# A change to a kernel

A Trainium2 kernel in Tile. Each change is traced through the code before it is run; then its result is given, and at the end why.

## The inputs

From the reference program:

~~~python
kernel_name = 'mk_prb_d1_jaxref_r4_4aa810'
~~~

The reference program's inputs, by name, type and shape:

~~~text
L0_attn_hidden_states: float32 [4, 1024, 512]
L0_attn_Wq: float32 [512, 2048]
L0_attn_bq: float32 [2048]
L0_attn_Wcmp: float32 [512, 1]
L0_attn_bcmp: float32 [1]
L0_attn_Wk: float32 [512, 128]
L0_attn_bk: float32 [128]
L0_attn_Wv: float32 [512, 128]
L0_attn_bv: float32 [128]
L0_attn_Wlk: float32 [512, 2048]
L0_attn_blk: float32 [2048]
L0_attn_Wlv: float32 [512, 2048]
L0_attn_blv: float32 [2048]
L0_attn_qn_w: float32 [128]
L0_attn_kn_w: float32 [128]
L0_attn_Wo: float32 [2048, 512]
L0_attn_bo: float32 [512]
L0_ffn_input2: float32 [512, 512]
L0_ffn_scale: float32 []
L0_ffn_scale1: float32 []
~~~

## The kernel

This version passes the check below. Lines that stand in the diff are not repeated here, as marked.

~~~python
import math
from contextlib import ExitStack
import numpy as np
import concourse.bass as bass
import concourse.tile as tile
from concourse import mybir
from concourse.bass import ds, ts
from concourse.masks import make_identity
from concourse._compat import with_exitstack
F32 = mybir.dt.float32
BF16 = mybir.dt.bfloat16
U32 = mybir.dt.uint32
AF = mybir.ActivationFunctionType
ALU = mybir.AluOpType
AX = mybir.AxisListType
P = 128
D = 128
RATIO = 4
ROPE = 64
HALF = ROPE // 2
BLK = 32
NB = P // BLK
EPS_LN = 1e-5
EPS_RMS = 1e-6
NEG = -1e30
TAKEN = 3e38
TAKEN_FROM = 1e38
FP8_MIN_NORMAL = 2.0**-6
FP8_OVERFLOW = 1.1 * 2.0**119
@with_exitstack
def kernel_body(
    ctx: ExitStack,
    tc: tile.TileContext,
    hidden: bass.AP,
    Wq: bass.AP,
    bq: bass.AP,
    Wcmp: bass.AP,
    bcmp: bass.AP,
    Wk: bass.AP,
    bk: bass.AP,
    Wv: bass.AP,
    bv: bass.AP,
    Wlk: bass.AP,
    blk: bass.AP,
    Wlv: bass.AP,
    blv: bass.AP,
    qn_w: bass.AP,
    kn_w: bass.AP,
    Wo: bass.AP,
    bo: bass.AP,
    input2: bass.AP,
    scale: bass.AP,
    scale1: bass.AP,
    rope: bass.AP,
    rows: bass.AP,
    out: bass.AP,
):
    nc = tc.nc
    B, S, HID = hidden.shape
    NH = Wq.shape[1] // D
    KK = HID // P
    NCH = S // P
    NU = NH // 2
    NE = P // RATIO
    NT = B * NCH
    assert S // RATIO <= 2 * P and NU == 8 and HID == 512
    const = ctx.enter_context(tc.tile_pool(name="const", bufs=1))
    work = ctx.enter_context(tc.tile_pool(name="work", bufs=2))
    dram = ctx.enter_context(tc.tile_pool(name="dram", bufs=2, space=bass.MemoryType.DRAM))
    psum = ctx.enter_context(tc.tile_pool(name="psum", bufs=2, space=bass.MemoryType.PSUM))
# ... lines 71 to 79 stand in the diff
        xt = work.tile([P, HID], F32, tag="x", name=f"x_{t}", bufs=3)
        nc.sync.dma_start(xt, hidden[b, ts(c, P), :])
        x_tiles[t] = xt
    def load_angles(t):
        c = t % NCH
        cs = work.tile([P, ROPE], F32, tag="cs", name=f"cs_{t}")
        nc.sync.dma_start(cs, rope[ts(c, P), :])
        cse = work.tile([NE, ROPE], F32, tag="cse", name=f"cse_{t}")
        nc.sync.dma_start(
# ... lines 89 to 200 stand in the diff
            m.bitcast(U32), v.bitcast(U32), 0x7F800000, None, ALU.bitwise_and
# ... lines 202 to 241 stand in the diff
        nc.gpsimd.tensor_scalar(r, ss, mul, eps, ALU.mult, ALU.add)
        nc.gpsimd.tensor_tensor(r, r, nhalf[: ss.shape[0], 0:n], ALU.pow)
        return r
    def square_sum(acc, src, name):
        junk = work.tile([P, D], BF16, tag="junk", name=f"junk_{name}", bufs=1)
        nc.scalar.activation(junk[: src.shape[0]], src, AF.Square, accum_out=acc)
    def rotate(th, cs, nh, a, name):
        p = th.shape[0]
        a = a.rearrange("p (h t f) -> p h t f", h=nh, t=2)
        bb = work.tile([P, 4, 2, HALF], F32, tag="ropeb", name=f"rb_{name}", bufs=1)
        bb = bb[:p, 0:nh]
        x12 = th[:, :, 0:ROPE].rearrange("p h (t f) -> p h t f", t=2)
        def wide(v):
            return v.unsqueeze(1).unsqueeze(1).to_broadcast([p, nh, 2, HALF])
        nc.gpsimd.tensor_tensor(bb, x12, wide(cs[:, HALF:ROPE]), ALU.mult)
        nc.vector.tensor_tensor(a, x12, wide(cs[:, 0:HALF]), ALU.mult)
        nc.vector.tensor_tensor(x12[:, :, 0, :], a[:, :, 0, :], bb[:, :, 1, :], ALU.subtract)
        nc.vector.tensor_tensor(x12[:, :, 1, :], a[:, :, 1, :], bb[:, :, 0, :], ALU.add)
    entries = {}
    chunks = {}
    def chunk_prep(t):
        b, c = divmod(t, NCH)
        xt = x_tiles[t]
        if c == 0:
            entries[b] = (
# ... lines 267 to 290 stand in the diff
                lp[0:1, 0:P],
                wcmp_sb[:, k : k + 1],
                xnT[:, k, :],
# ... lines 294 to 302 stand in the diff
        def over_r(v):
# ... lines 304 to 318 stand in the diff
        )
        entT = work.tile([P, KK, NE], F32, tag="entT", name=f"entT_{t}", bufs=1)
        nc.vector.tensor_reduce(
            entT.rearrange("p k n -> p (k n)"),
            prod.rearrange("p k (n r) -> p (k n) r", r=RATIO),
# ... lines 324 to 343 stand in the diff
        square_sum(ess, ep[0:NE, 0:D], f"e{t}")
# ... lines 345 to 384 stand in the diff
        w = units[n]
        for i in heads:
            square_sum(w["ss"][:, i : i + 1], w["qp"][:, ts(i, D)], f"{n}_{i}")
    def spread(n):
        w = units[n]
        w["r"] = rstd_of(w["ss"], 4, 1.0 / D, EPS_RMS, f"r_{n}")
    def normalize(n):
        t, u = place(n)
        w = units[n]
        qp, r = w.pop("qp"), w["r"]
        th = work.tile([P, 4, D], F32, tag="th", name=f"th_{n}", bufs=1)
        for i in range(4):
            nc.vector.scalar_tensor_tensor(
                th[:, i, :],
                qp[:, ts(i, D)],
                r[:, i : i + 1],
                norm_w[:, i // 2, :],
                ALU.mult,
                ALU.mult,
            )
        thb = work.tile([P, NB, 2, 2 * BLK], F32, tag="thb", name=f"thb_{n}", bufs=1)
        spare = thb.rearrange("p b t x -> p (b t x)")[:, 0 : 4 * ROPE]
        rotate(th, angles[t][0], 4, spare, f"{n}")
        w["th"], w["thb"] = th, thb
    def turn_keys(n):
        w = units[n]
        th = w.pop("th").rearrange("p g (b i) -> p b g i", i=BLK)
        thb = w.pop("thb")
        nc.vector.transpose(
            thb[:, :, 0, :].rearrange("p b (i g) -> p b g i", g=2), th[:, :, 0:2, :]
        )
        nc.vector.transpose(
            thb[:, :, 1, :].rearrange("p b (g i) -> p b g i", g=2), th[:, :, 2:4, :]
        )
        turned = dram.tile([NB, NB, BLK, 4 * BLK], F32, tag="qk", name=f"qk_{n}")
        for a in range(NB):
            nc.sync.dma_start(
                turned[a].rearrange("b j x -> j b x"),
                thb[ds(a * BLK, BLK)].rearrange("p b t x -> p b (t x)"),
            )
        w["turned"] = turned
    def fetch_keys(n):
        w = units[n]
        turned = w.pop("turned").rearrange("a b j (t x) -> t (b j) a x", t=2)
        qT = work.tile([P, NB, 2 * BLK], F32, tag="qT", name=f"qT_{n}")
        lkT = work.tile([P, NB, 2 * BLK], F32, tag="lkT", name=f"lkT_{n}", bufs=NU + 2)
        nc.sync.dma_start(qT, turned[0])
        nc.sync.dma_start(lkT, turned[1])
        w["qT"], w["lkT"] = qT.rearrange("p a (i g) -> p (a i) g", g=2), lkT
    def values_of(n):
        t, u = place(n)
        xnT = chunks[t]
        vp = pp(f"vp_{n}")
        for k in range(KK):
            nc.tensor.matmul(
                vp[:, 0:256],
                xnT[:, k, :],
                wlv_sb[u][:, k, :],
                start=(k == 0),
                stop=(k == KK - 1),
            )
        units[n]["vp"] = vp
    def keep_values(n):
        w = units[n]
        lv = work.tile([P, 2, D], F32, tag="lv", name=f"lv_{n}", bufs=NU + 2)
        nc.scalar.copy(lv.rearrange("p h d -> p (h d)"), w.pop("vp")[:, 0:256])
        w["lv"] = lv
    heads = {}
    probs = [work.tile([P, 512], F32, name=f"prob_{h}", bufs=1) for h in range(2)]
    def columns(n):
        t, _ = place(n)
        c = t % NCH
        lo = 0 if c else P
        m = (c + 1) * NE
        return c, m, ds(lo, 2 * P - lo), ds(2 * P, m)
    def scores(n, h):
        t, _ = place(n)
        c, m, loc, spa = columns(n)
        w = units[n]
        qT, lkT = w["qT"], w["lkT"]
        ckT, _ = entries[t // NCH]
        sc = psum.tile([P, 512], F32, tag="sc", name=f"sc_{n}_{h}")
        q = qT[:, :, h]
        nc.tensor.matmul(sc[:, loc], ident_b, mask_b[:, loc], start=True, stop=False)
        if c:
            nc.tensor.matmul(
                blocks(sc[:, 0:P]),
                q,
                units[n - NU]["lkT"][:, :, ds(h * BLK, BLK)],
                start=False,
                stop=False,
            )
        nc.tensor.matmul(
            blocks(sc[:, P : 2 * P]), q, lkT[:, :, ds(h * BLK, BLK)], start=False, stop=True
        )
        nc.tensor.matmul(sc[:, spa], q, ckT[:, 0:m], start=True, stop=False)
        nc.tensor.matmul(
            sc[:, ds(2 * P + m - NE, NE)],
            ident_b,
            mask_b[:, 2 * P : 2 * P + NE],
            start=False,
            stop=True,
        )
        heads[n, h] = {"sc": sc}
    def weigh(n, h):
        c, m, loc, spa = columns(n)
        w = heads[n, h]
        sc = w.pop("sc")
        top = work.tile([P, 8], F32, tag="top", name=f"top_{n}_{h}")
        neg = work.tile([P, 2], F32, tag="neg", name=f"neg_{n}_{h}")
        tot = work.tile([P, 2], F32, tag="tot", name=f"tot_{n}_{h}", bufs=3)
        taken = work.tile([P, 2 * P], BF16, tag="taken", name=f"taken_{n}_{h}")
        prob = probs[h]
        if n % (NU * NCH) == 0:
            nc.gpsimd.memset(prob[:, 2 * P + NE : 4 * P], 0.0)
        nc.vector.reduce_max(neg[:, 0:1], sc[:, loc], AX.X, negate=True)
        nc.vector.max(top, sc[:, spa])
        nc.vector.tensor_scalar(neg[:, 1:2], top[:, 0:1], -1.0, 1e29, ALU.mult, ALU.min)
        nc.vector.match_replace(taken[:, 0:m], top, sc[:, spa], TAKEN)
        nc.scalar.activation(
            prob[:, loc], sc[:, loc], AF.Exp, bias=neg[:, 0:1], accum_out=tot[:, 0:1]
        )
        nc.scalar.activation(prob[:, spa], sc[:, spa], AF.Exp, bias=neg[:, 1:2])
        w.update(tot=tot, taken=taken, prob=prob)
    def settle(n, h):
        c, m, loc, spa = columns(n)
        w = heads[n, h]
        tot, taken, prob = w["tot"], w["taken"], w["prob"]
        nc.vector.scalar_tensor_tensor(
            prob[:, spa],
            taken[:, 0:m],
            TAKEN_FROM,
            prob[:, spa],
            ALU.is_ge,
            ALU.mult,
            accum_out=tot[:, 1:2],
# ... lines 521 to 528 stand in the diff
    def of_heads(tile_, n):
        g = 2 * len(parts_of(n))
        return tile_[:, 0 : NB * g * BLK].rearrange("p (b g i) -> p b g i", g=g, i=BLK)
    def turn(n):
        parts = parts_of(n)
        g = len(parts)
        pb = work.tile([P, 1024], F32, tag="probB", name=f"probB_{n}", bufs=1)
        pb = of_heads(pb, n)
        for h in range(2):
            prob = heads.pop((n, h))["prob"]
            nc.vector.transpose(
                pb[:, :, ds(h * g, g), :],
                prob[:, parts[0] * P : (parts[-1] + 1) * P].rearrange(
                    "p (g b i) -> p b g i", b=NB, i=BLK
                ),
            )
        turned = dram.tile([P, 1024], F32, tag="pr", name=f"pr_{n}")
        turned = turned[:, 0 : NB * 2 * g * BLK]
        nc.sync.dma_start(turned, pb.rearrange("p b g i -> p (b g i)"))
        units[n]["pr"] = turned
    def fetch(n):
        probT = work.tile([P, 1024], F32, tag="probT", name=f"probT_{n}", bufs=1)
        probT = of_heads(probT, n)
        turned = units[n].pop("pr").rearrange("(a j) (b x) -> b j a x", a=NB, b=NB)
        for b in range(NB):
            nc.sync.dma_start(
                probT[ds(b * BLK, BLK)].rearrange("j a g i -> j a (g i)"), turned[b]
            )
        units[n]["probT"] = probT
    def values(n):
        t, _ = place(n)
        _, cv = entries[t // NCH]
        w, parts = units[n], parts_of(n)
        cp = psum.tile([P, 2, P], F32, tag="ctx", name=f"cp_{n}", bufs=1)
        probT = w.pop("probT")
        for h in range(2):
            for i in parts:
                if i < 2:
                    v = (w if i else units[n - NU])["lv"][:, h, :]
                else:
                    v = cv[:, i - 2, :]
                nc.tensor.matmul(
                    blocks(cp[:, h, :]),
                    v,
                    probT[:, :, h * len(parts) + i - parts[0], :],
                    start=(i == parts[0]),
                    stop=(i == parts[-1]),
# ... lines 576 to 584 stand in the diff
        t, u = place(n)
# ... lines 586 to 643 stand in the diff
    "L0_attn_Wlv", "L0_attn_blv", "L0_attn_qn_w", "L0_attn_kn_w", "L0_attn_Wo", "L0_attn_bo",
    "L0_ffn_input2", "L0_ffn_scale", "L0_ffn_scale1",
]
_OUTS = [((4, 1024, 512), "float32")]
def _constants(seq):
    freq = np.float32(1.0) / np.float32(10000.0) ** (
        np.arange(HALF, dtype=np.float32) * np.float32(2.0 / ROPE)
    )
    ang = np.arange(seq, dtype=np.float32)[:, None] * freq[None, :]
    rope = np.concatenate([np.cos(ang), np.sin(ang)], axis=1).astype(np.float32)
    r = np.arange(P) % 32
    rows = [(r // 3 == s) for s in range(3)] + [(r % 3 == k) for k in range(3)]
    return {"rope": rope, "rows": np.stack(rows, axis=1).astype(np.float32)}
def kernel(**inputs):
    import concourse.bacc as _bacc
    from concourse.bass_utils import run_bass_kernel_spmd as _run
    nc = _bacc.Bacc("TRN2", target_bir_lowering=False, num_devices=1)
    given = {name: np.ascontiguousarray(inputs[name]).reshape(np.shape(inputs[name]) or (1,)) for name in _INS}
    given.update(_constants(given[_INS[0]].shape[1]))
    arrays, args = {}, []
    for name, a in given.items():
        arrays[f"in_{name}_dram"] = a
        args.append(
            nc.dram_tensor(
                f"in_{name}_dram", a.shape, mybir.dt.from_np(a.dtype), kind="ExternalInput"
            ).ap()
        )
    for i, (shape, dtype) in enumerate(_OUTS):
        dt = mybir.dt.from_np(np.dtype(dtype))
        args.append(nc.dram_tensor(f"out_{i}_dram", shape, dt, kind="ExternalOutput").ap())
    with tile.TileContext(nc) as tc:
        kernel_body(tc, *args)
    r = _run(nc, [arrays], core_ids=[0])
    return r.results[0]["out_0_dram"]
~~~

## The check

Each version is built for the chip and then run in the instruction-level simulator with its race detector on. The run must end, and the outputs must be finite and agree with the reference within bounds. A version can fail by a data race, a semaphore race, a deadlock, NaN or inf, wrong values, a read of memory that it has not written, or a refusal by the build. The simulator fills memory that was never written with NaN and refuses most reads of bytes that still belong to an earlier tile. Tile gives a tile its slot at its first write; tiles of one tag take their slots in the order in which the code first writes them, while other ready work may be reordered; a deadlock over slots is found when the kernel is built.

## Change 1, to the kernel above

~~~diff
--- before.py
+++ after.py
@@ -71,9 +71,10 @@
     def blocks(v):
         return v.rearrange("p (b i) -> p b i", i=BLK)
     def scratch(name, shape=(P, 512), dtype=F32):
-        return work.tile(list(shape), dtype, tag="scratch", name=name)
+        return work.tile(list(shape), dtype, tag="scratch", name=name, bufs=3)
     def pp(name):
         return psum.tile([P, 512], F32, tag="pp", name=name, bufs=2)
+    ctx.enter_context(tc.manual_schedule())
     x_tiles, angles = {}, {}
     def load_x(t):
         b, c = divmod(t, NCH)
@@ -89,112 +90,109 @@
             cse, rope.rearrange("(n r) f -> n r f", r=RATIO)[ts(c, NE), RATIO - 1, :]
         )
         angles[t] = (cs, cse)
+    wqk_sb = [const.tile([P, KK, 512], F32, name=f"wqk_{u}") for u in range(NU)]
+    wlv_sb = [const.tile([P, KK, 256], F32, name=f"wlv_{u}") for u in range(NU)]
+    wo_sb = [const.tile([P, 2, HID], F32, name=f"wo_{u}") for u in range(NU)]
+    def load_wqk(u, engine):
+        for i, w in enumerate((Wq, Wlk)):
+            engine.dma_start(
+                wqk_sb[u][:, :, ts(i, 256)], w[:, ts(u, 256)].rearrange("(k p) n -> p k n", p=P)
+            )
+    def load_wlv(u, engine):
+        engine.dma_start(wlv_sb[u], Wlv[:, ts(u, 256)].rearrange("(k p) n -> p k n", p=P))
+    def load_wo(u, engine):
+        engine.dma_start(wo_sb[u], Wo[ts(u, 256), :].rearrange("(h p) n -> p h n", p=P))
     load_x(0)
+    load_wqk(0, nc.sync)
     load_angles(0)
-    wcmp_sb = const.tile([P, KK], F32, name="wcmp_sb")
-    with nc.allow_non_contiguous_dma(reason="512 words once"):
-        nc.sync.dma_start(wcmp_sb, Wcmp.rearrange("(k p) o -> p (k o)", p=P))
-    bcmp_sb = const.tile([1, 1], F32, name="bcmp_sb")
-    nc.sync.dma_start(bcmp_sb, bcmp.partition_broadcast(1))
-    scales = const.tile([P, 2], F32, name="scales")
-    nc.sync.dma_start(scales[:, 0:1], scale.partition_broadcast(P))
-    nc.sync.dma_start(scales[:, 1:2], scale1.partition_broadcast(P))
-    rows_sb = const.tile([P, 6], F32, name="rows_sb")
-    nc.sync.dma_start(rows_sb, rows)
+    load_wlv(0, nc.sync)
     wkv_sb = const.tile([P, KK, 2 * D], F32, name="wkv_sb")
     nc.sync.dma_start(wkv_sb[:, :, 0:D], Wk.rearrange("(k p) n -> p k n", p=P))
     nc.sync.dma_start(wkv_sb[:, :, D : 2 * D], Wv.rearrange("(k p) n -> p k n", p=P))
+    load_wqk(1, nc.sync)
+    load_x(1)
+    load_angles(1)
+    load_wlv(1, nc.sync)
+    load_wqk(2, nc.sync)
+    load_wlv(2, nc.sync)
+    bias_f = work.tile([P, 1024], F32, tag="probT", name="bias_f", bufs=1)[0:BLK, 0:512]
+    nc.vector.memset(bias_f, 0.0)
+    wcmp_sb = const.tile([P, KK], F32, name="wcmp_sb")
+    with nc.allow_non_contiguous_dma(reason="512 words once"):
+        nc.scalar.dma_start(wcmp_sb, Wcmp.rearrange("(k p) o -> p (k o)", p=P))
+    nc.scalar.dma_start(bias_f[0:NU, 0:256], bq.rearrange("(u n) -> u n", u=NU))
+    nc.scalar.dma_start(bias_f[0:NU, 256:512], blk.rearrange("(u n) -> u n", u=NU))
+    nc.scalar.dma_start(bias_f[NU : NU + 1, 0:D], bk.partition_broadcast(1))
+    nc.scalar.dma_start(bias_f[NU : NU + 1, D : 2 * D], bv.partition_broadcast(1))
     norm_w = const.tile([P, 2, D], F32, name="norm_w")
-    nc.sync.dma_start(norm_w[:, 0, :], qn_w.partition_broadcast(P))
-    nc.sync.dma_start(norm_w[:, 1, :], kn_w.partition_broadcast(P))
-    bias_f = work.tile([P, 1024], F32, tag="probT", name="bias_f", bufs=1)[:, 0:512]
-    nc.vector.memset(bias_f, 0.0)
-    for u in range(NU):
-        s, j = divmod(u, 4)
-        at = ds(32 * j + 3 * s, 3)
-        nc.gpsimd.dma_start(bias_f[at, 0:256], bq[ts(u, 256)].partition_broadcast(3))
-        nc.gpsimd.dma_start(bias_f[at, 256:512], blk[ts(u, 256)].partition_broadcast(3))
-    nc.gpsimd.dma_start(bias_f[6:9, 0:D], bk.partition_broadcast(3))
-    nc.gpsimd.dma_start(bias_f[6:9, D : 2 * D], bv.partition_broadcast(3))
-    wqk_sb, wlv_sb, wo_sb = [], [], []
-    for u in range(NU):
-        wqk = const.tile([P, KK, 512], F32, name=f"wqk_{u}")
-        nc.sync.dma_start(
-            wqk[:, :, 0:256], Wq[:, ts(u, 256)].rearrange("(k p) n -> p k n", p=P)
-        )
-        nc.sync.dma_start(
-            wqk[:, :, 256:512], Wlk[:, ts(u, 256)].rearrange("(k p) n -> p k n", p=P)
-        )
-        wlv = const.tile([P, KK, 256], F32, name=f"wlv_{u}")
-        nc.sync.dma_start(wlv, Wlv[:, ts(u, 256)].rearrange("(k p) n -> p k n", p=P))
-        wqk_sb.append(wqk)
-        wlv_sb.append(wlv)
-        if u == 0:
-            load_x(1)
-            load_angles(1)
-    for u in range(NU):
-        wo = const.tile([P, 2, HID], F32, name=f"wo_{u}")
-        nc.sync.dma_start(wo, Wo[ts(u, 256), :].rearrange("(h p) n -> p h n", p=P))
-        wo_sb.append(wo)
+    nc.scalar.dma_start(norm_w[:, 0, :], qn_w.partition_broadcast(P))
+    nc.scalar.dma_start(norm_w[:, 1, :], kn_w.partition_broadcast(P))
+    bcmp_sb = const.tile([1, 1], F32, name="bcmp_sb")
+    nc.scalar.dma_start(bcmp_sb, bcmp.partition_broadcast(1))
+    scales = const.tile([P, 2], F32, name="scales")
+    nc.scalar.dma_start(scales[:, 0:1], scale.partition_broadcast(P))
+    nc.scalar.dma_start(scales[:, 1:2], scale1.partition_broadcast(P))
+    nhalf = const.tile([P, 4], F32, name="nhalf")
+    nc.vector.memset(nhalf, -0.5)
+    ones = const.tile([1, P], F32, name="ones")
+    nc.vector.memset(ones, 1.0)
     ident = const.tile([P, P], F32, name="ident")
     make_identity(nc, ident)
     ident_b = const.tile([P, P], BF16, name="ident_b")
-    nc.vector.tensor_copy(ident_b, ident)
-    ones = const.tile([1, P], F32, name="ones")
-    nc.vector.memset(ones, 1.0)
-    nhalf = const.tile([P, 4], F32, name="nhalf")
-    nc.vector.memset(nhalf, -0.5)
-    mask_f = scratch("mask_f")
-    nc.gpsimd.memset(mask_f[:, 0 : 2 * P + NE], 0.0)
-    for cols, step, base, mult in (
-        (ds(0, P), 1, 0, -1),
-        (ds(P, P), -1, 0, 1),
-        (ds(2 * P, NE), -RATIO, 1 - RATIO, 1),
-    ):
-        n = NE if step == -RATIO else P
-        nc.gpsimd.affine_select(
-            out=mask_f[:, cols],
-            in_=mask_f[:, cols],
-            compare_op=ALU.is_ge,
-            fill=NEG,
-            base=base,
-            pattern=[[step, n]],
-            channel_multiplier=mult,
-        )
+    inv = const.tile([P, 1], F32, name="inv")
+    bias_b = const.tile([P, 512], BF16, name="bias_b")
+    nc.vector.memset(bias_b, 0.0)
+    sel = const.tile([P, NU + 1], BF16, name="sel")
     mask_b = const.tile([P, 2 * P + NE], BF16, name="mask_b")
-    nc.vector.tensor_copy(mask_b, mask_f[:, 0 : 2 * P + NE])
-    sel = const.tile([P, NU + 1, P], BF16, name="sel")
-    nc.vector.memset(sel, 0.0)
-    for u in range(NU + 1):
-        s, j = divmod(u, 4)
-        at = ds(32 * j, 32)
-        nc.vector.tensor_copy(
-            sel[at, u, :], rows_sb[at, s : s + 1].to_broadcast([32, P])
-        )
-    nc.vector.tensor_scalar(
-        norm_w[:, 0, :], norm_w[:, 0, :], 1.0 / math.sqrt(D), None, ALU.mult
-    )
-    inv = const.tile([P, 2], F32, name="inv")
-    nc.vector.reciprocal(inv, scales)
-    def split_rows(dst, src, np_, tag):
-        part = scratch(f"part_{tag}", (P, 512), BF16)
-        acc = work.tile([P, 1024], F32, tag="probB", name=f"acc_{tag}", bufs=1)[:, 0:512]
-        for k in range(3):
-            nc.vector.tensor_copy(part[:np_], src[:np_])
-            if k < 2:
-                nc.vector.tensor_tensor(src[:np_], src[:np_], part[:np_], ALU.subtract)
-            pick = rows_sb[:np_, 3 + k : 4 + k]
-            if k == 0:
-                nc.vector.tensor_scalar(acc[:np_], part[:np_], pick, None, ALU.mult)
-            else:
-                nc.vector.scalar_tensor_tensor(
-                    acc[:np_], part[:np_], pick, acc[:np_], ALU.mult, ALU.add
-                )
-        nc.vector.tensor_copy(dst, acc[:np_])
-    bias_b = const.tile([P, 512], BF16, name="bias_b")
-    split_rows(bias_b, bias_f, P, "in")
+    bo_sb = const.tile([P, HID], F32, name="bo_sb")
+    blvT = const.tile([P, NH], F32, name="blvT")
+    def small_constants():
+        nc.vector.tensor_copy(ident_b, ident)
+        nc.vector.tensor_scalar(
+            norm_w[:, 0, :], norm_w[:, 0, :], 1.0 / math.sqrt(D), None, ALU.mult
+        )
+        part = work.tile([P, 1024], F32, tag="probB", name="part", bufs=1).bitcast(BF16)
+        part = part[0:BLK, 0:512]
+        nc.vector.tensor_copy(bias_b[0:BLK, :], bias_f)
+        nc.vector.tensor_tensor(bias_f, bias_f, bias_b[0:BLK, :], ALU.subtract)
+        nc.vector.tensor_copy(part, bias_f)
+        nc.vector.tensor_copy(bias_b[BLK : 2 * BLK, :], part)
+        nc.vector.tensor_tensor(bias_f, bias_f, part, ALU.subtract)
+        nc.vector.tensor_copy(bias_b[2 * BLK : 3 * BLK, :], bias_f)
+        nc.vector.tensor_tensor(
+            sel, ident[:, 0 : NU + 1], ident[:, BLK : BLK + NU + 1], ALU.add
+        )
+        nc.vector.tensor_tensor(
+            sel, sel, ident[:, 2 * BLK : 2 * BLK + NU + 1], ALU.add
+        )
+    def masks():
+        mask_f = scratch("mask_f")
+        nc.gpsimd.memset(mask_f[:, 0 : 2 * P + NE], 0.0)
+        for cols, step, base, mult in (
+            (ds(0, P), 1, 0, -1),
+            (ds(P, P), -1, 0, 1),
+            (ds(2 * P, NE), -RATIO, 1 - RATIO, 1),
+        ):
+            n = NE if step == -RATIO else P
+            nc.gpsimd.affine_select(
+                out=mask_f[:, cols],
+                in_=mask_f[:, cols],
+                compare_op=ALU.is_ge,
+                fill=NEG,
+                base=base,
+                pattern=[[step, n]],
+                channel_multiplier=mult,
+            )
+        nc.vector.tensor_copy(mask_b, mask_f[:, 0 : 2 * P + NE])
+    def late_constants():
+        nc.gpsimd.dma_start(bo_sb, bo.partition_broadcast(P))
+        with nc.allow_non_contiguous_dma(reason="2048 words once"):
+            nc.gpsimd.dma_start(blvT, blv.rearrange("(h d) -> d h", d=D))
+        nc.vector.tensor_scalar(blvT, blvT, 0.5, None, ALU.mult)
+        nc.vector.tensor_tensor(inv, scales[:, 0:1], scales[:, 1:2], ALU.mult)
+        nc.vector.reciprocal(inv, inv)
     def quantize(dst, src, scalar, tag):
-        v = scratch(f"qv_{tag}")
+        v = scratch(f"qv_{tag}") if tag[0] == "x" else src
         m = scratch(f"qm_{tag}")
         nc.vector.tensor_scalar(v, src, scalar, None, ALU.mult)
         nc.vector.tensor_scalar(
@@ -202,40 +200,19 @@
         )
         nc.vector.tensor_scalar(m, m, FP8_MIN_NORMAL, 1.5 * 2.0**20, ALU.max, ALU.mult)
         nc.gpsimd.tensor_tensor(v, v, m, ALU.add)
+        yield
         nc.gpsimd.tensor_tensor(v, v, m, ALU.subtract)
+        yield
         nc.gpsimd.tensor_scalar(m, v, FP8_OVERFLOW, 0.0, ALU.mult, ALU.mult)
+        yield
         nc.gpsimd.tensor_tensor(dst, v, m, ALU.add)
+        yield
     w2_sb = const.tile([P, KK, HID], BF16, name="w2_sb")
     def load_w2():
         for k in range(KK):
             w2f = scratch(f"w2f_{k}")
             nc.gpsimd.dma_start(w2f, input2[ts(k, P), :])
-            quantize(w2_sb[:, k, :], w2f, scales[:, 1:2], f"w2_{k}")
-            yield
-    bias_o = const.tile([P, HID], BF16, name="bias_o")
-    nc.vector.memset(bias_o, 0.0)
-    def out_bias():
-        blvT = const.tile([P, NH], F32, name="blvT")
-        blv_n = scratch("blv_n", (NH, D))
-        nc.gpsimd.dma_start(blv_n, blv.rearrange("(h d) -> h d", d=D))
-        bt = pp("blvT_ps")
-        nc.tensor.transpose(bt[:, 0:NH], blv_n, ident[:NH, :NH])
-        nc.scalar.mul(blvT, bt[:, 0:NH], 0.5)
-        bo3 = scratch("bo3", (3, HID))
-        nc.gpsimd.dma_start(bo3, bo.partition_broadcast(3))
-        yield
-        ps = pp("bias_o_ps")
-        for h in range(NH):
-            nc.tensor.matmul(
-                ps[0:3, :],
-                blvT[:, h : h + 1].to_broadcast([P, 3]),
-                wo_sb[h // 2][:, h % 2, :],
-                start=(h == 0),
-                stop=(h == NH - 1),
-            )
-        nc.vector.tensor_tensor(bo3, bo3, ps[0:3, :], ALU.add)
-        split_rows(bias_o[0:3, :], bo3, 3, "out")
-        yield
+            yield from quantize(w2_sb[:, k, :], w2f, scales[:, 1:2], f"w2_{k}")
     def rstd_of(ss, n, mul, eps, name):
         r = work.tile([P, 4], F32, tag="rstd", name=name, bufs=4)
         r = r[: ss.shape[0], 0:n]
@@ -267,24 +244,26 @@
                 work.tile([P, 2 * P], F32, tag="ckT", name=f"ckT_{b}"),
                 work.tile([P, 2, D], F32, tag="cv", name=f"cv_{b}"),
             )
-            nc.gpsimd.memset(entries[b][1], 0.0)
         ckT, cv = entries[b]
         st = work.tile([P, 8], F32, tag="lnst", name=f"lnst_{t}")
         nc.vector.bn_stats(st[:, 0:6], xt)
         nc.vector.bn_aggr(st[:, 6:8], st[:, 0:6])
         r = rstd_of(st[:, 7:8], 1, 1.0, EPS_LN, f"lnr_{t}")
-        yield
+        yield "A0"
+        if c == 0:
+            nc.gpsimd.memset(cv, 0.0)
+        yield "B0"
         xn = scratch(f"xn_{t}")
         nc.vector.tensor_scalar(xn, xt, st[:, 6:7], r, ALU.subtract, ALU.mult)
-        yield
+        yield "A1"
         xp = pp(f"xp_{t}")
         for k in range(KK):
             nc.tensor.transpose(xp[:, ts(k, P)], xn[:, ts(k, P)], ident)
-        yield
+        yield "B1"
         xnT = work.tile([P, KK, P], F32, tag="xnT", name=f"xnT_{t}")
         nc.scalar.copy(xnT.rearrange("p k s -> p (k s)"), xp)
         chunks[t] = xnT
-        yield
+        yield "A2"
         lp = pp(f"lp_{t}")
         for k in range(KK):
             nc.tensor.matmul(
@@ -294,9 +273,9 @@
                 start=(k == 0),
                 stop=(k == KK - 1),
             )
-        yield
-        wl = work.tile([1, NE, RATIO], F32, tag="wl", name=f"wl_{t}", bufs=1)
-        wlf = wl.rearrange("p n r -> p (n r)")
+        yield "B2"
+        wlf = work.tile([P, P], F32, tag="few", name=f"wl_{t}", bufs=1)[0:1, :]
+        wl = wlf.rearrange("p (n r) -> p n r", r=RATIO)
         red = work.tile([1, 2, NE], F32, tag="red", name=f"red_{t}", bufs=1)
         nc.vector.tensor_scalar(wlf, lp[0:1, 0:P], bcmp_sb[0:1, 0:1], None, ALU.add)
         nc.vector.tensor_reduce(red[:, 0, :], wl, AX.X, ALU.max)
@@ -304,15 +283,15 @@
             return v.unsqueeze(2).to_broadcast([1, NE, RATIO])
         nc.vector.tensor_tensor(wl, wl, over_r(red[:, 0, :]), ALU.subtract)
         nc.scalar.activation(wlf, wlf, AF.Exp)
-        yield
+        yield "A3"
+        yield "B3"
         nc.vector.tensor_reduce(red[:, 1, :], wl, AX.X, ALU.add)
         nc.vector.reciprocal(red[:, 1, :], red[:, 1, :])
         nc.vector.tensor_tensor(wl, wl, over_r(red[:, 1, :]), ALU.mult)
-        yield
-        yield
+        yield "A4"
         wp = pp(f"wp_{t}")
         nc.tensor.matmul(wp[:, 0:P], ones, wlf, start=True, stop=True)
-        yield
+        yield "B4"
         prod = scratch(f"prod_{t}", (P, KK, P))
         nc.vector.tensor_tensor(
             prod, xnT, wp[:, 0:P].unsqueeze(1).to_broadcast([P, KK, P]), ALU.mult
@@ -324,20 +303,24 @@
             AX.X,
             ALU.add,
         )
-        yield
+        yield "A5"
         ep = pp(f"ep_{t}")
-        nc.tensor.matmul(
-            ep[0:NE, 0 : 2 * D], sel[:, NU, 0:NE], bias_b[:, 0 : 2 * D], start=True, stop=False
-        )
         for k in range(KK):
             nc.tensor.matmul(
                 ep[0:NE, 0 : 2 * D],
                 entT[:, k, :],
                 wkv_sb[:, k, :],
-                start=False,
-                stop=(k == KK - 1),
-            )
-        yield
+                start=(k == 0),
+                stop=False,
+            )
+        nc.tensor.matmul(
+            ep[0:NE, 0 : 2 * D],
+            sel[:, NU : NU + 1].to_broadcast([P, NE]),
+            bias_b[:, 0 : 2 * D],
+            start=False,
+            stop=True,
+        )
+        yield "B5"
         g, o = divmod(c * NE, P)
         nc.scalar.copy(cv[o : o + NE, g, :], ep[0:NE, D : 2 * D])
         ess = work.tile([NE, 1], F32, tag="ess", name=f"ess_{t}", bufs=1)
@@ -345,40 +328,45 @@
         er = rstd_of(ess, 1, 1.0 / D, EPS_RMS, f"er_{t}")
         ck = work.tile([NE, 1, D], F32, tag="ck", name=f"ck_{t}", bufs=1)
         nc.scalar.copy(ck[:, 0, :], ep[0:NE, 0:D])
-        yield
+        yield "A6"
+        yield "B6"
         nc.vector.scalar_tensor_tensor(
             ck[:, 0, :], ck[:, 0, :], er, norm_w[0:NE, 1, :], ALU.mult, ALU.mult
         )
-        ra = scratch(f"ra_e{t}", (NE, ROPE))
+        ra = work.tile([P, P], F32, tag="few", name=f"ra_e{t}", bufs=1)[0:NE, 0:ROPE]
         rotate(ck, angles[t][1], 1, ra, f"e{t}")
-        x8 = work.tile([P, KK * P], BF16, tag="x8", name=f"x8_{t}", bufs=1)
-        quantize(x8, xnT.rearrange("p k s -> p (k s)"), scales[:, 0:1], f"x_{t}")
-        yield
-        yield
+        yield "A7"
         cp = pp(f"cp_{t}")
         nc.tensor.transpose(cp[:, 0:NE], ck[:, 0, :], ident[:NE, :NE])
+        yield "B7"
+        nc.vector.tensor_copy(ckT[:, ts(c, NE)], cp[:, 0:NE])
+        yield "A8"
+    def chunk_eight(t):
+        xt, xnT = x_tiles[t], chunks[t]
+        x8 = work.tile([P, KK * P], BF16, tag="x8", name=f"x8_{t}", bufs=1)
+        src = xnT.rearrange("p k s -> p (k s)")
+        yield from quantize(x8, src, scales[:, 0:1], f"x_{t}")
         fp = pp(f"fp_{t}")
         for k in range(KK):
             nc.tensor.matmul(
                 fp, x8[:, ts(k, P)], w2_sb[:, k, :], start=(k == 0), stop=(k == KK - 1)
             )
-        nc.vector.tensor_copy(ckT[:, ts(c, NE)], cp[:, 0:NE])
+        yield
         f = scratch(f"f_{t}")
-        nc.vector.tensor_scalar(f, fp, inv[:, 0:1], inv[:, 1:2], ALU.mult, ALU.mult)
+        nc.vector.scalar_tensor_tensor(f, fp, inv, bo_sb, ALU.mult, ALU.add)
         nc.gpsimd.tensor_tensor(xt, xt, f, ALU.add)
-        yield
     units = {}
     def place(n):
         return divmod(n, NU)
     def queries(n):
         t, u = place(n)
         xnT = chunks[t]
-        qp = psum.tile([P, 512], F32, tag="qp", name=f"qp_{n}", bufs=1)
-        nc.tensor.matmul(qp, sel[:, u, :], bias_b, start=True, stop=False)
+        qp = psum.tile([P, 512], F32, tag="qp", name=f"qp_{n}")
         for k in range(KK):
-            nc.tensor.matmul(
-                qp, xnT[:, k, :], wqk_sb[u][:, k, :], start=False, stop=(k == KK - 1)
-            )
+            nc.tensor.matmul(qp, xnT[:, k, :], wqk_sb[u][:, k, :], start=(k == 0), stop=False)
+        nc.tensor.matmul(
+            qp, sel[:, u : u + 1].to_broadcast([P, P]), bias_b, start=False, stop=True
+        )
         ss = work.tile([P, 4], F32, tag="ss", name=f"ss_{n}")
         units[n] = {"qp": qp, "ss": ss}
     def squares(n, heads):
@@ -521,8 +509,11 @@
         )
         nc.vector.tensor_scalar(tot, tot, 1e-9, None, ALU.max)
         nc.vector.reciprocal(tot, tot)
+        nc.vector.tensor_scalar(prob[:, spa], prob[:, spa], tot[:, 1:2], None, ALU.mult)
+    def settle_window(n, h):
+        _, _, loc, _ = columns(n)
+        prob, tot = heads[n, h]["prob"], heads[n, h]["tot"]
         nc.scalar.mul(prob[:, loc], prob[:, loc], tot[:, 0:1])
-        nc.vector.tensor_scalar(prob[:, spa], prob[:, spa], tot[:, 1:2], None, ALU.mult)
     def parts_of(n):
         c, m, _, _ = columns(n)
         return range(0 if c else 1, 3 if m <= P else 4)
@@ -576,9 +567,18 @@
                 )
         w["cp"] = cp
     def keep_context(n):
+        _, u = place(n)
         w = units[n]
-        cT = work.tile([P, 2, P], F32, tag="cT", name=f"cT_{n}")
-        nc.scalar.mul(cT, w.pop("cp"), 0.5)
+        cT = work.tile([P, 2, P], F32, tag="cT", name=f"cT_{n}", bufs=1)
+        cp = w.pop("cp")
+        for h in range(2):
+            nc.scalar.activation(
+                cT[:, h, :],
+                cp[:, h, :],
+                AF.Identity,
+                bias=blvT[:, 2 * u + h : 2 * u + h + 1],
+                scale=0.5,
+            )
         w["cT"] = cT
     outs = {}
     def to_output(n):
@@ -586,58 +586,88 @@
         b, c = divmod(t, NCH)
         if u == 0:
             outs[t] = psum.tile([P, HID], F32, tag="out", name=f"op_{t}", bufs=1)
-            nc.tensor.matmul(outs[t], sel[:, 0, :], bias_o, start=True, stop=False)
         op, cT = outs[t], units[n].pop("cT")
         for h in range(2):
             nc.tensor.matmul(
-                op, cT[:, h, :], wo_sb[u][:, h, :], start=False, stop=(u == NU - 1 and h == 1)
+                op,
+                cT[:, h, :],
+                wo_sb[u][:, h, :],
+                start=(u == 0 and h == 0),
+                stop=(u == NU - 1 and h == 1),
             )
         if u == NU - 1:
             xt = x_tiles[t]
             nc.vector.tensor_tensor(xt, xt, op, ALU.add)
             nc.sync.dma_start(out[b, ts(c, P), :], xt)
     NN = NT * NU
-    for _ in load_w2():
-        pass
-    for _ in chunk_prep(0):
-        pass
-    setup = out_bias()
-    prep = iter(())
-    def for_unit(n, *steps):
+    running = []
+    def steps(n=1):
+        for g in running:
+            for _ in range(n):
+                next(g, None)
+    def until(g, step):
+        for at in g:
+            if at == step:
+                break
+    def for_unit(n, *todo):
         if 0 <= n < NN:
-            for f, *more in steps:
+            for f, *more in todo:
                 f(n, *more)
-    with tc.manual_schedule():
-        for s in range(-3, NN + 2):
-            t, u = place(s)
-            if u == 5 and t + 2 < NT:
-                prep = chunk_prep(t + 2)
-            if u == 3 and 0 <= t and t + 2 < NT:
-                load_x(t + 2)
-            for_unit(s, (scores, 0), (scores, 1))
-            for_unit(s - 2, (keep_context,))
-            for_unit(s, (weigh, 0), (weigh, 1))
-            for_unit(s + 2, (queries,))
-            for_unit(s, (settle, 0))
-            for_unit(s + 2, (squares, (0, 1)))
-            for_unit(s, (settle, 1))
-            for_unit(s + 2, (squares, (2, 3)), (spread,))
-            for_unit(s, (turn,))
-            if s == 0:
-                for _ in setup:
-                    pass
-            for_unit(s - 2, (to_output,))
-            next(prep, None)
-            for_unit(s - 1, (values,))
-            for_unit(s + 1, (values_of,))
-            for_unit(s + 2, (normalize,), (turn_keys,))
-            for_unit(s, (fetch,))
-            for_unit(s + 1, (keep_values,))
-            for_unit(s + 2, (fetch_keys,))
-            next(prep, None)
-            if u == 6 and 0 <= t and t + 2 < NT:
-                load_angles(t + 2)
-            units.pop(s - 1 - NU, None)
+    first, eight_weights = chunk_prep(0), load_w2()
+    until(first, "A2")
+    small_constants()
+    until(first, "B2")
+    masks()
+    for s in range(-2, NN + 2):
+        t, u = place(s)
+        if s == -1:
+            running = [chunk_prep(1)]
+        if u == 6 and 0 <= t and t + 2 < NT:
+            running = [*running[-2:], chunk_prep(t + 2)]
+        if u == 2 and 0 <= t < NT:
+            running = [*running[-2:], chunk_eight(t)]
+        if u == 3 and 0 <= t and t + 2 < NT:
+            load_x(t + 2)
+        for_unit(s, (scores, 0), (scores, 1))
+        for_unit(s - 2, (keep_context,))
+        for_unit(s, (weigh, 0), (weigh, 1))
+        for_unit(s + 2, (queries,))
+        for_unit(s, (settle, 0), (settle, 1))
+        if s == -2:
+            until(first, "A4")
+        steps()
+        for_unit(s + 2, (squares, (0, 1, 2, 3)), (spread,))
+        for_unit(s, (settle_window, 0), (settle_window, 1))
+        for_unit(s - 2, (to_output,))
+        if s == -2:
+            until(first, "A5")
+        if s == -1:
+            until(first, "A7")
+        steps()
+        for_unit(s, (turn,))
+        for_unit(s + 1, (values_of,))
+        for_unit(s + 2, (normalize,))
+        for_unit(s - 1, (values,))
+        for_unit(s, (fetch,))
+        for_unit(s + 2, (turn_keys,), (fetch_keys,))
+        for_unit(s + 1, (keep_values,))
+        if s == -1:
+            until(first, "A8")
+        if s < NU:
+            if s < 2:
+                for _ in range(4):
+                    next(eight_weights, None)
+            if s == -1:
+                late_constants()
+            if 3 <= s + 5 < NU:
+                load_wqk(s + 5, nc.gpsimd)
+            if 3 <= s + 4 < NU:
+                load_wlv(s + 4, nc.gpsimd)
+            if 0 <= s + 1 < NU:
+                load_wo(s + 1, nc.gpsimd)
+        if u == 6 and 0 <= t and t + 2 < NT:
+            load_angles(t + 2)
+        units.pop(s - 1 - NU, None)
 _INS = [
     "L0_attn_hidden_states", "L0_attn_Wq", "L0_attn_bq", "L0_attn_Wcmp", "L0_attn_bcmp",
     "L0_attn_Wk", "L0_attn_bk", "L0_attn_Wv", "L0_attn_bv", "L0_attn_Wlk", "L0_attn_blk",
~~~

### Trace

1. Hunks in order.
- `scratch` goes from the pool's 2 slots to 3. `manual_schedule` now opens before all setup.
- Weight tiles are allocated together and loaded through helpers on sync or gpsimd. Small loads move to the scalar queue. `bias_f` shrinks to 32 rows, `sel` to `[P, 9]`. `rows_sb`, `split_rows` and `bias_o` go; `bo_sb`, `blvT`, `late_constants` come.
- `quantize` becomes a generator, in place for w2.
- `chunk_prep` gets labelled yields, `wl` and `ra` share tag "few", the cv memset moves, and the ep bias matmul goes last.
- `chunk_eight` is split off. `qp` takes 2 banks, with its bias matmul last.
- `settle_window` is split from `settle`. `cT` has 1 buffer and gains a blv bias. `op` loses its bias matmul.
- The driver loop is rewritten.

2. Space. PSUM: pp 2, qp 2, sc 2, ctx 1, out 1 = 8 banks of 8. SBUF: scratch +2 KiB and `bo_sb` +2 KiB, against `bias_o` −1 KiB, `sel` about −2.2 KiB and `cT` −1 KiB; "few" replaces the old `wl`. Growth is about nil.

3. Does the new selector pick the right bias? `sel` sums `ident[:, 0:9]`, `ident[:, 32:41]` and `ident[:, 64:73]`, so column u is 1 at rows u, 32+u and 64+u. `bias_b` gets the first bf16 part in rows 0–31, the residue in 32–63, the second residue in 64–95; the memset leaves 96–127 zero. Row u holds bq and blk of unit u from `"(u n) -> u n"`, row 8 bk and bv. The product is the three-part sum. VectorE's two-input ops there start both inputs at partition 0, so the Trainium skill's quadrant rule on two SBUF inputs is met. `part` is a BF16 bitcast of an F32 tile, 512 of 2048 columns, written before it is read. The printed bitcast elsewhere keeps the element size; how the builder widens the last dim is not printed.

4. Are constants written before use? `nhalf`, `ones` and `ident` precede `until(first, "A2")`. `ident_b`, `sel`, `bias_b` and scaled `norm_w` come in `small_constants`, before `queries(0)` at s=-2. `masks` precedes `scores(0)`. `late_constants` runs at s=-1; `blvT` is first read by `keep_context(0)` at s=2 and `inv`, `bo_sb` by `chunk_eight(0)` at s=4. Each precedes its reader.

5. Do weights arrive under their index? wqk 0–2 are up front; s+5 loads 3..7 at s=-2..2, while `queries(3)` is at s=1 and `queries(7)` at s=5. wlv 3..7 load at s=-1..3, read by `values_of(3)` at s=2 and `values_of(7)` at s=6. wo 0..7 load at s=-1..6, read by `to_output(n)` at s=n+2. w2 takes 4 rows × 4 yields = 16 `next` calls, and s=-2..1 gives 16; the fourth yield follows the write of `dst`. `fp_0` comes at s=4. All complete in time.

6. Can pp (2 slots) deadlock in program order? The first `steps()` runs consumers, the second producers. Start: `xp_0`, `lp_0`, `wp_0`, each read before the next but one. At s=-1 `ep_0` is read before `vp_0`; `keep_values(0)` precedes `cp_0`. At s=0 `xp_1` is outstanding with `vp_1`, which is read in the same trip, and `xp_1` is read by the first steps of s=1.

7. With `chunk_eight(0)` from s=2: quantize yields four times at s=2 and 3, `fp_0` is written in the first steps of s=4, after `prep1` has read `wp_1`. In the second steps `ep_1` reuses the slot of `wp_1`, already read, then `f_0` reads `fp_0`, then `vp_5` takes its slot. Middle trips: prep starts at u=6, so u=4 reads `ep` before `fp` is written. At s=6 `running` is `[prep1, eight0, prep2]`: `cp_1` is written in the second steps while `prep2` reaches only B0, and it is read at s=7 before `xp_2`. Never is a third tile needed with two unread.

8. Scratch with 3 slots: at u=2 `qv` and `qm` are held to the second steps of u=3; `prod` at u=3 takes the third and is read in its own segment; `f` at u=4 follows the last quantize read. w2's pairs run in blocks of four `next` calls, so nothing interleaves; `xn_1` is read within s=0 before `w2f_2`. This closes.

9. "few", one slot: `wl_0` is last read by the `wp_0` matmul at s=-2, `ra_e0` is written at s=-1, `wl_1` at s=2. For `prep2`, `wl_2` comes at s=9, `ra_e1` at s=6. No crossing.

10. Other single or double buffers. `cT(s-2)` is written after `to_output(s-3)` in the trip before. `ctx`: `keep_context(s-2)` precedes `values(s-1)`. `op_t` restarts with `start=(u == 0 and h == 0)`, after the previous `op` was added to `xt`; the Trainium skill's PSUM page says such a first matmul overwrites. `xnT_2` is written at s=8, after `values_of(7)` at s=6. `x_3` loads at s=11, after the store of `x_0` at s=9. `cs_2` loads at the end of s=6, after `normalize(7)` at s=5. `probT`: `values(s-1)` precedes `fetch(s)`. lkT and lv with 10 slots: `scores(s)` reads unit s-8 before `fetch_keys(s+2)`, and `values(s-1)` reads lv s-9 before `keep_values(s+1)`.

11. Does chunk data meet its readers? `ckT` of chunk 1 is copied at s=7, `scores(8)` runs at s=8; later chunks finish at u=6. The moved cv memset is before B0, the scalar copy into cv after B5. `xt` gets `f` at u=4, `op` at u=1 of the next chunk. `settle_window` runs after both `settle` calls and before `turn` pops `heads`.

12. Is the output bias equal? The old one put bo plus 0.5·blv@Wo into `op`. Now `cT = 0.5*cp + blvT[:, 2u+h]` with `blvT` halved, on partitions d, and `bo_sb` is added in `f`. `inv` is 1/(scale·scale1). The same sum results. `scalar_tensor_tensor(f, fp, inv, bo_sb, ...)` has one PSUM tensor input, which is allowed.

13. Startup order: scalar DMAs into `bias_f` wait for an early vector memset; vector then waits on those DMAs and on `x_0`. No cycle. `until` breaks out of a generator held by `first`, so it resumes.

14. Forecast: no fault found. The riskiest access is `fp_0` and `ep_1` sharing pp at s=4, closed by `prep1` reading `wp_1` first and `f_0` reading `fp_0` before `vp_5`. Residual doubt is the size-changing bitcast and unseen lines. The version should pass.

Verdict before the run: it passes the check (chance of passing: 82 in 100).

### Result

The version passed the check. It also gave the right result on a Trainium2 chip.

## Why change 1 passed

A near version deadlocked:

~~~text
DeadlockException: Deadlock detected!
Tile vp_5_932 (needed by I-933, InstMatmult from kernel.py::428) is waiting for a slot of tag 'pp' of pool 'psum' (bufs=2); all of that tag's slots are held by ep_1_916, fp_0_922.
Tile probT_4_953 (needed by I-954, InstDMACopy from kernel.py::546) is waiting for a slot of tag 'probT' of pool 'work' (bufs=1); all of that tag's slots are held by probT_3_829.
If the tiles on a line above must be live at the same time, raise bufs= for their tag or give some of them another tag.
  line 705, in kernel: with tile.TileContext(nc) as tc:
~~~

From that version to this one:

~~~diff
--- before.py
+++ after.py
@@ -347,5 +347,4 @@
         src = xnT.rearrange("p k s -> p (k s)")
         yield from quantize(x8, src, scales[:, 0:1], f"x_{t}")
-        yield
         fp = pp(f"fp_{t}")
         for k in range(KK):
@@ -624,5 +623,5 @@
         if s == -1:
             running = [chunk_prep(1)]
-        if u == 5 and 0 <= t and t + 2 < NT:
+        if u == 6 and 0 <= t and t + 2 < NT:
             running = [*running[-2:], chunk_prep(t + 2)]
         if u == 2 and 0 <= t < NT:
~~~

The easiest place to break was tag `pp`, whose two slots ("bufs=2" in the message) serve both generators and `values_of`. At s=4 the first `steps()` lets `chunk_prep(1)` read `wp_1` and only then lets `chunk_eight(0)` write `fp_0`. The second writes `ep_1` and lets `f_0` read `fp_0`. `values_of(5)` follows, and `vp_5` takes the slot of `fp_0`.

The near version has one more `yield` before `fp = pp(f"fp_{t}")`. `fp_0` is then written in the second steps of s=4, beside `ep_1`, and both readers fall in the first steps of s=5. The message names exactly that: `vp_5` waits while `ep_1_916, fp_0_922` hold `pp`. Under `manual_schedule` those readers follow `weigh(5)`, which needs `scores(5)`, queued on TensorE behind `vp_5`. `probT_4` likely waits as a consequence: `values(3)`, which frees `probT_3`, also follows `vp_5`.

The start at `u == 6` guards a later point. With `u == 5`, `cp_1` and `xp_2` would both be unread when `vp_7` comes at s=6 (not run alone).

The rule is from the code and message: under `manual_schedule`, a tile needs a free slot whose last use does not wait, through its data or its engine's written order, for the tile's own write or for work queued behind it.

The trace in hindsight. The forecast was right, and step 7 decided it: its order at s=4 is the one that the near version breaks, with the same three tiles. Its later point, `cp_1` read at s=7 before `xp_2`, covers the start at `u == 6`.

Step 6 is false as worded: "The first `steps()` runs consumers, the second producers" holds for the `pp` tiles of `chunk_prep` only. `fp_0` is written in the first steps of s=4 and read in the second, as step 7 itself says.

Step 8 puts `prod` at u=3, which holds from chunk 2 on; `prod_1` comes at s=4, after the last quantize read of s=3, so its conclusion stands. Step 1 lists `blvT` among what comes, but the old `out_bias` already had that tile; only its load and its use change.

Step 3 left the size-changing `bitcast(BF16)` open, and step 14 added unseen lines; the pass settles both for this version.

To carry over. When generators stepped between fixed instructions share a two-slot PSUM tag, list for each trip which tiles are still unread when the next one is written. One added yield or an earlier start can put a third tile ahead of both readers.
